# A change to a kernel

A Trainium2 kernel in raw Bass. Each change is traced through the code before it is run; then its result is given, and at the end why.

## The inputs

From the reference program:

~~~python
kernel_name = 'mk_cond_seq_d1_seqx_r2_45b632'
~~~

The reference program's inputs, by name, type and shape:

~~~text
x: float32 [2, 2048, 512]
cond_1024: float32 [2, 512]
L0_cond_Wqkv: float32 [512, 1536]
L0_cond_Wproj: float32 [512, 512]
L0_cond_bproj: float32 [512]
L0_cond_W1: float32 [512, 2048]
L0_cond_b1: float32 [2048]
L0_cond_W2: float32 [2048, 512]
L0_cond_b2: float32 [512]
L0_cond_g1: float32 [512]
L0_cond_be1: float32 [512]
L0_cond_g2: float32 [512]
L0_cond_be2: float32 [512]
L0_cond_Wada: float32 [512, 3072]
L0_cond_bada: float32 [3072]
~~~

## The kernel

This version passes the check below. Parts that the changes do not touch are left out, as marked.

~~~python
from contextlib import ExitStack
import concourse.bass as bass
from concourse import mybir
F32 = mybir.dt.float32
F32R = mybir.dt.float32r
BF16 = mybir.dt.bfloat16
ACT = mybir.ActivationFunctionType
ALU = mybir.AluOpType
AX = mybir.AxisListType
P = 128
BATCH, SEQ, D = 2, 2048, 512
HEADS, HD = 16, 32
HID = 4 * D
TOK = BATCH * SEQ
KT = D // P
HT = HID // P
CH = 512
NCH = TOK // CH
TT = CH // P
GH = P // HD
NG = BATCH * HEADS // GH
KEYT = SEQ // P
QC = SEQ // CH
SCALE = float(HD) ** -0.5
EPS = 1e-5
NEG = -1e30
LOWEST = -3e38
# ... lines 28 to 30 left out
def raw(ap):
    return ap.bitcast(F32)
def terms(a_hi, a_lo, b_hi, b_lo):
    return ((a_hi, b_hi), (a_lo, b_hi), (a_hi, b_lo))
def await_count(eng, carrier, sem, value):
    eng.wait_ge(sem, value)
    eng.sem_inc(carrier, 1)
class Common:
    def __init__(self, nc, ctx):
        def sb(name, shape, dt=F32):
            return ctx.enter_context(nc.sbuf_tensor(name, shape, dt))
        def dram(name, shape):
            return nc.dram_tensor(name, shape, F32, kind="Internal").ap()
        self.ident = sb("ident", [P, P])
# ... lines 45 to 47 left out
        self.ones = sb("ones", [P, P])
        self.vcol = sb("vcol", [P, V_ROWS])
        self.cond_t = sb("cond_t", [P, KT, BATCH])
        self.mod = sb("mod", [P, BATCH, 24])
        self.aff1 = sb("aff1", [P, BATCH, 2, KT])
        self.aff2 = sb("aff2", [P, BATCH, 2, KT])
# ... lines 54 to 60 stand in the diff
def wave(eng, body, pairs, last_differs=True):
    with eng.Fori(0, pairs - 1) as i:
        for u in range(2):
            body(2 * i + u, u, True)
    for u in range(2):
        body(2 * (pairs - 1) + u, u, u == 0)
def newton_rstd(nc, dve, link, ve, sd, r, t):
    link(nc.vector.reciprocal(r, sd))
    link(nc.vector.tensor_tensor(t, r, r, ALU.mult))
    link(nc.vector.tensor_tensor(t, t, ve, ALU.mult))
    link(nc.vector.tensor_scalar(t, t, -0.5, 1.5, ALU.mult, ALU.add))
    link(nc.vector.tensor_tensor(r, r, t, ALU.mult))
def phase_qkv(nc, K, x, cond, wada, bada, vecs, wqkv):
    with ExitStack() as ctx:
        def sb(name, shape, dt=F32):
            return ctx.enter_context(nc.sbuf_tensor(name, shape, dt))
        def pb(name, shape):
            return ctx.enter_context(nc.psum_tensor(name, shape, F32))
        def sem(name):
            return ctx.enter_context(nc.semaphore(name))
# ... lines 81 to 128 left out
        qk_stored = [sem(f"a_{n}_stored") for n in "qk"]
        v_stored = sem("a_v_stored")
        chain = sem("a_dve_chain")
        held = sem("a_wait_carrier")
        block = ctx.enter_context(nc.Block())
        @block.sync
        def _(sp):
            sp.dma_start(cnd[:, 0, :], cond).then_inc(v_loaded, 16)
            for at, v in vecs:
                n = v.shape[0] // P
                sp.dma_start(vrow[at:at + n, :], v.rearrange("(t p) -> t p", p=P)).then_inc(v_loaded, 16)
# ... lines 140 to 142 left out
            with nc.sync.Fori(0, NCH // 2) as i:
                for u in range(2):
                    n = 2 * i + u
                    await_count(sp, held, x_free, n + 1)
                    sp.dma_start(xs[:, u, :, :],
                                 x[bass.ds(n * CH, CH), :].rearrange("(t p) d -> p t d", p=P)).then_inc(x_loaded[u], 16)
        @block.gpsimd
        def _(pool):
            nc.gpsimd.memset(K.ident[:, :], 0.0).then_inc(c_ready, 1)
# ... lines 152 to 154 left out
            nc.gpsimd.memset(K.ones[:, :], 1.0).then_inc(c_ready, 1)
# ... lines 156 to 163 left out
        def _(act):
            act.wait_ge(v_loaded, 16 * (1 + len(vecs)))
            nc.scalar.activation(cnd[:, 1, :], cnd[:, 0, :], ACT.Exp, scale=-1.0).then_inc(silu_e, 1)
            act.wait_ge(w_loaded, 16 * KT)
            for t in range(KT):
                nc.scalar.activation(w_hi[:, t, :], w_raw[:, t, :], ACT.Copy).then_inc(w_hi_ready, 1)
# ... lines 170 to 172 left out
            def body(n, u, more):
                if more:
                    std(n + 1)
                for j in range(2 * KT):
                    act.wait_ge(acc_ready, NT * n + j + 1 + 1)
                    nc.scalar.activation(st_hi[:, j // KT, j % KT, :], acc[j % 4][:, :], ACT.Copy).then_inc(hi_ready, 1)
# ... lines 179 to 184 left out
                for half in range(2):
                    act.wait_ge(qk_stored[half], 32 * (n + 1))
                act.wait_ge(v_stored, 16 * (n + 1))
            def store_qk(n, half):
                act.wait_ge(acc_free, NT * n + KT * (half + 1) + 4)
                for part, st in enumerate((st_hi, st_lo)):
                    act.dma_start(K.qk[half, part, :, bass.ds(n * CH, CH)].rearrange("(t p) n -> p t n", p=P),
                                  raw(st[:, half, :, :])).then_inc(qk_stored[half], 16)
# ... lines 193 to 195 left out
        def _(dve):
# ... lines 197 to 204 left out
            nc.vector.tensor_tensor(cnd[:, 2, :], cnd[:, 1, :], cnd[:, 0, :], ALU.mult).then_inc(silu_r, 1)
# ... lines 206 to 218 left out
            for t in range(KT):
                dve.wait_ge(w_hi_ready, t + 1)
                nc.vector.tensor_tensor(w_lo[:, t, :], w_raw[:, t, :], raw(w_hi[:, t, :]), ALU.subtract).then_inc(w_split, 1)
            dve.sem_inc(x_free, 2)
            dve.sem_inc(tp_free, 2)
            dve.sem_inc(acc_free, 4)
            base = links[0]
            CHAINS = 7
            def norm(n, u):
                at = [0]
                def lk(ins):
                    at[0] += 1
                    ins.then_inc(chain, 1)
                    dve.wait_ge(chain, n * CHAINS + base + at[0])
# ... lines 233 to 236 left out
                dve.sem_inc(held, 1)
# ... lines 238 to 240 left out
                nc.vector.tensor_scalar(ve[:, :], mv[:, :, 1], EPS, None, ALU.add).then_inc(var_ready, 1)
# ... lines 242 to 244 left out
                for t in range(TT):
                    nc.vector.tensor_scalar(xn[:, t, :], xs[:, u, t, :], mv[:, t, 0:1], rstd[:, t:t + 1],
                                            ALU.subtract, ALU.mult).then_inc(xn_ready, 1)
                dve.wait_ge(xn_ready, TT * (n + 1))
                dve.sem_inc(x_free, 1)
            def modulate(n, u, t):
                b = n // (NCH // BATCH)
                dve.wait_ge(tp_ready, n * KT + t + 1 + 1)
                nc.vector.tensor_scalar(y32[:, t % 2, :], tp[t % 2][:, :], aff(b, 0, t), aff(b, 1, t),
                                        ALU.mult, ALU.add).then_inc(tp_free, 1)
# ... lines 255 to 257 left out
                nc.vector.tensor_tensor(xm_lo[:, u, t, :], y32[:, t % 2, :], raw(xm_hi[:, u, t, :]),
                                        ALU.subtract).then_inc(xm_ready, 1)
            def aff(b, which, t):
                if isinstance(b, int):
                    return K.aff1[:, b, which, t:t + 1]
                return K.aff1[:, bass.ds(b, 1), which, t:t + 1]
            def body(n, u, more):
                if more:
                    norm(n + 1, 1 - u)
                    dve.wait_ge(acc_ready, NT * n + 1)
                for j in range(NT):
                    if more and 0 <= j - AHEAD < KT:
                        modulate(n + 1, 1 - u, j - AHEAD)
                    if j < 2 * KT:
                        dve.wait_ge(hi_ready, 2 * KT * n + j + 1)
                        nc.vector.tensor_tensor(st_lo[:, j // KT, j % KT, :], acc[j % 4][:, :],
                                                raw(st_hi[:, j // KT, j % KT, :]), ALU.subtract).then_inc(acc_free, 1)
# ... lines 275 to 279 left out
                dve.sem_inc(v_ready, 1)
# ... lines 281 to 285 left out
        def _(pe):
            pe.wait_ge(c_ready, 9)
            pe.wait_ge(v_loaded, 16 * (1 + len(vecs)))
            nc.tensor.transpose(misc[:, 0:V_ROWS], vrow[:, :], K.ident[0:V_ROWS, 0:V_ROWS]).then_inc(small_pe, 1)
            pe.wait_ge(silu_r, 1)
            pe.wait_ge(small_dve, 1)
            for t in range(KT):
                ins = nc.tensor.transpose(misc[:, 64 + t * BATCH:64 + (t + 1) * BATCH], cnd[:, 2, t * P:(t + 1) * P],
                                          K.ident[0:BATCH, 0:BATCH])
# ... lines 295 to 302 left out
            pe.sem_inc(tp_ready, 1)
            pe.sem_inc(acc_ready, 1)
            def turn(n, t):
                pe.wait_ge(tp_free, n * KT + t + 1)
                if t == 0:
                    pe.wait_ge(xn_ready, TT * (n + 1))
                for s in range(TT):
                    ins = nc.tensor.transpose(tp[t % 2][:, s * P:(s + 1) * P], xn[:, s, t * P:(t + 1) * P], K.ident[:, :])
                ins.then_inc(tp_ready, 1)
            def body(n, u, more):
                pe.wait_ge(xm_ready, 2 * KT * (n + 1))
                for j in range(NT):
                    if more and 0 <= j - AHEAD < KT:
                        turn(n + 1, j - AHEAD)
                    pe.wait_ge(acc_free, NT * n + j + 1)
                    for t in range(KT):
                        if j < 2 * KT:
                            cols = slice(j * P, (j + 1) * P)
                            ops = terms(w_hi[:, t, cols], w_lo[:, t, cols], xm_hi[:, u, t, :], xm_lo[:, u, t, :])
                        else:
                            cols = slice((j - 2 * KT) * P, (j - 2 * KT + 1) * P)
                            ops = terms(xm_hi[:, u, t, cols], xm_lo[:, u, t, cols], w_hi[:, t, 2 * D:], w_lo[:, t, 2 * D:])
                        for k, (a, b) in enumerate(ops):
                            ins = nc.tensor.matmul(acc[j % 4][:, :], a, b, start=(t == 0 and k == 0),
                                                   stop=(t == KT - 1 and k == 2))
                    ins.then_inc(acc_ready, 1)
            for t in range(KT):
                turn(0, t)
            pe.wait_ge(w_split, KT)
# ... lines 332 to 375 stand in the diff
        def pb(name, shape):
            return ctx.enter_context(nc.psum_tensor(name, shape, F32))
        def sem(name):
# ... lines 379 to 401 stand in the diff
        m_ready = sem("b_m_ready")
        m_stored = sem("b_m_stored")
        mx_ready = sem("b_mx_ready")
        mx_free = sem("b_mx_free")
        mcol_ready = sem("b_mcol_ready")
        st_ready = sem("b_st_ready")
        exp_done = sem("b_exp_done")
        pv_done = sem("b_pv_done")
# ... lines 410 to 417 stand in the diff
        block = ctx.enter_context(nc.Block())
        def st_count(g, pairs):
            return 2 * L.NS * g + pairs + 1
        def exp_count(g, pairs):
            return 2 * L.NS * g + pairs + 2
        def pv_count(g, steps):
# ... lines 424 to 431 stand in the diff
                    body(2 * i + u, u, True)
            body(NG - 2, 0, True)
            body(NG - 1, 1, False)
        @block.sync
# ... lines 436 to 520 stand in the diff
            per_group(nc.sync, body)
        @block.gpsimd
        def _(pool):
# ... lines 524 to 622 stand in the diff
            pe.sem_inc(st_ready, 1)
# ... lines 624 to 708 stand in the diff
        def sb(name, shape, dt=F32):
            return ctx.enter_context(nc.sbuf_tensor(name, shape, dt))
        def pb(name, shape):
            return ctx.enter_context(nc.psum_tensor(name, shape, F32))
        def sem(name):
            return ctx.enter_context(nc.semaphore(name))
# ... lines 715 to 756 left out
        o_free = sem("p_o_free")
# ... lines 758 to 772 left out
        held = sem("c_wait_carrier")
        block = ctx.enter_context(nc.Block())
        @block.sync
        def _(sp):
            sp.dma_start(bias[:, :], bproj.rearrange("(a n) -> a n", a=1)).then_inc(w_loaded, 16)
            sp.dma_start(w_raw[:, :, :], wproj.rearrange("(t p) n -> p t n", p=P)).then_inc(w_loaded, 16)
            with nc.sync.Fori(0, NCH // 2) as i:
                for u in range(2):
                    n = 2 * i + u
                    b = n // (NCH // BATCH)
                    await_count(sp, held, o_free, n + 1)
                    sp.dma_start(o_in[:, u, :, :],
                                 K.o[bass.ds(b * KT, KT), :, bass.ds((n % (NCH // BATCH)) * CH, CH)].rearrange("g p n -> p g n")).then_inc(o_loaded[u], 16)
                    await_count(sp, held, x_free, n + 1)
                    sp.dma_start(xs[:, u, :, :],
                                 x[bass.ds(n * CH, CH), :].rearrange("(t p) d -> p t d", p=P)).then_inc(x_loaded[u], 16)
        @block.gpsimd
        def _(pool):
            pool.dma_start(ada[:, :, :], wada[:, M0 * P:M1 * P].rearrange("(t p) n -> p t n", p=P)).then_inc(ada_loaded, 16)
            def body(n, u):
                for t in range(KT):
# ... lines 794 to 796 left out
                    nc.gpsimd.tensor_tensor(o_lo[:, t, :], o_in[:, u, t, :], raw(o_hi[:, t, :]), ALU.subtract).then_inc(lo_ready, 1)
                pool.wait_ge(lo_ready, KT * (n + 1))
                pool.sem_inc(o_free, 1)
            pool.sem_inc(o_free, 2)
# ... lines 801 to 804 left out
        def _(act):
            act.wait_ge(w_loaded, 32)
            nc.scalar.activation(bias_hi[:, :], bias[:, :], ACT.Copy).then_inc(w_hi_ready, 1)
            nc.scalar.activation(w_hi[:, :, :], w_raw[:, :, :], ACT.Copy).then_inc(w_hi_ready, 1)
            def high(n, u):
                act.wait_ge(o_loaded[u], 16 * (n // 2) + 16)
                act.wait_ge(acc_ready, TT * n + 1)
                for t in range(KT):
                    nc.scalar.activation(o_hi[:, t, :], o_in[:, u, t, :], ACT.Copy).then_inc(hi_ready, 1)
            def body(n, u, more):
# ... lines 815 to 822 left out
                for hl, t in enumerate((xm_hi, xm_lo)):
                    act.dma_start(K.xm2[hl, :, bass.ds(n * CH, CH)].rearrange("(t p) n -> p t n", p=P),
                                  raw(t[:, :, :])).then_inc(xm_stored, 16)
                act.wait_ge(x2_stored[u], 16 * (n // 2) + 16)
                act.sem_inc(x_free, 1)
                act.wait_ge(xm_stored, 32 * (n + 1))
                act.sem_inc(xm_free, 1)
            act.sem_inc(x_free, 2)
            act.sem_inc(xm_free, 1)
# ... lines 832 to 834 left out
        def _(dve):
# ... lines 836 to 869 left out
            def body(n, u, more):
                at = [0]
# ... lines 872 to 913 left out
        def _(pe):
# ... lines 915 to 928 left out
            def project(n):
                for s in range(TT):
# ... lines 931 to 933 left out
                    cols = slice(s * P, (s + 1) * P)
# ... lines 935 to 952 left out
def phase_mlp(nc, K, w1, w2, b2, out):
    with ExitStack() as ctx:
        def sb(name, shape, dt=F32):
            return ctx.enter_context(nc.sbuf_tensor(name, shape, dt))
        def pb(name, shape):
            return ctx.enter_context(nc.psum_tensor(name, shape, F32))
        def sem(name):
            return ctx.enter_context(nc.semaphore(name))
# ... lines 961 to 996 left out
        held = sem("m_wait_carrier")
        block = ctx.enter_context(nc.Block())
        @block.sync
        def _(sp):
# ... lines 1001 to 1015 left out
        def _(pool):
            pass
        @block.scalar
        def _(act):
            act.wait_ge(b_loaded, 16)
            nc.scalar.activation(bias_hi[:, :], bias[:, :], ACT.Copy).then_inc(bias_ready, 1)
            for i in range(2 * NP):
                act.wait_ge(w_loaded, 16 * (i + 1))
                dst = (w1_hi if i % 2 == 0 else w2_hi)[:, i // 2, :, :]
# ... lines 1025 to 1035 left out
        def _(dve):
# ... lines 1037 to 1061 left out
        def _(pe):
# ... lines 1063 to 1065 left out
            def multiply(n, j):
# ... lines 1067 to 1072 left out
                for s in range(TT):
                    cols = slice(s * P, (s + 1) * P)
# ... lines 1075 to 1084 left out
            with nc.tensor.Fori(0, NCH) as n:
                pe.wait_ge(xm_loaded, 16 * (n + 1))
                for j in range(HT + LAG):
                    if j < HT:
                        pe.wait_ge(hid_free, HT * n + j + 1)
                        cols = slice((j % KT) * P, (j % KT + 1) * P)
# ... lines 1091 to 1103 left out
        K = Common(nc, ctx)
# ... lines 1105 to 1115 left out
def kernel(**inputs):
# ... lines 1117 to 1122 left out
    for name in _INS:
        a = _np.ascontiguousarray(inputs[name])
        arrays[f"in_{name}_dram"] = a
        args.append(nc.dram_tensor(f"in_{name}_dram", a.shape, _mybir.dt.from_np(a.dtype), kind="ExternalInput").ap())
    for i, (shape, dtype) in enumerate(_OUTS):
        dt = _mybir.dt.from_np(_np.dtype(dtype))
        args.append(nc.dram_tensor(f"out_{i}_dram", shape, dt, kind="ExternalOutput").ap())
# ... lines 1130 to 1132 left out
~~~

## The check

Each version is built for the chip and then run in the instruction-level simulator with its race detector on. The run must end, and the outputs must be finite and agree with the reference within bounds. A version can fail by a data race, a semaphore race, a deadlock, NaN or inf, wrong values, a read of memory that it has not written, or a refusal by the build. The simulator fills memory that was never written with NaN and refuses most reads of bytes that still belong to an earlier tile. The race detector takes semaphore waits and drains, with what follows from them, as order. Queue order serves between TensorE's matmuls and transposes, except in the row-tile case below; on another engine it does not order a compute instruction's write after an earlier compute instruction's read, whatever the distance. It also counts as data races, when nothing orders them, two engines on one PSUM bank and 32-partition quadrant, reads included; two matmuls from different row tiles of one tiling mode into one bank and quadrant; and two Pool instructions in which different Q7 cores both read or both write the same 16 partitions, the cores being counted from each operand's start partition. A wait on an engine's compute instruction covers its earlier compute instructions. Most reads of SBUF or PSUM bytes last written under another tensor's name are refused, padding included.

## Change 1, to the kernel above

~~~diff
--- before.py
+++ after.py
@@ -54,7 +54,7 @@
         self.gate = sb("gate", [P, 2, BATCH, D])
         self.qk = dram("qk_scratch", (2, 2, D, TOK))
         self.v = dram("v_scratch", (TOK, D))
-        self.m = dram("m_scratch", (NG, 2, GH * KEYT, P))
+        self.m = dram("m_scratch", (QC, 2, GH * CH))
         self.o = dram("o_scratch", (NG, P, SEQ))
         self.x2 = dram("x2_scratch", (TOK, D))
         self.xm2 = dram("xm2_scratch", (2, D, TOK))
@@ -332,44 +332,74 @@
             wave(nc.tensor, body, NCH // 2)
 class Plan:
     def __init__(self):
-        self.steps = [(c, kt) for c in range(QC) for kt in range((c + 1) * TT)]
+        self.order = list(range(QC))[::-1]
+        self.steps = [(pos, kt) for pos, c in enumerate(self.order) for kt in range((c + 1) * TT)]
         self.NS = len(self.steps)
-        self.first = [self.steps.index((c, 0)) for c in range(QC)]
-        self.last = [self.steps.index((c, (c + 1) * TT - 1)) for c in range(QC)]
-        self.jobs = [(h, qt, kc, min(CH, (qt + 1) * P - kc * CH))
-                     for h in range(GH) for qt in range(KEYT) for kc in range(qt // TT + 1)]
-        self.NJ = len(self.jobs)
-        self.JOBS = self.NJ + 2
-        self.adds, done = [], 0
+        self.last = [self.steps.index((pos, (c + 1) * TT - 1)) for pos, c in enumerate(self.order)]
+        LATER = 3
+        self.batch = [[(pos, h, t, kc, min(CH, (c * TT + t + 1) * P - kc * CH))
+                       for kc in range(c + 1)[::-1] for h in range(GH) for t in range(TT)]
+                      for pos, c in enumerate(self.order)]
+        self.opening = self.batch[0] + [0]
+        self.items = []
+        for pos in (*range(1, QC), 0):
+            start = len(self.items)
+            self.items += self.batch[pos]
+            if pos != 1:
+                self.items.insert(start + (LATER if pos else 0), (pos or QC) - 1)
+        self.items.append(0)
+        self.NI = len(self.items)
+        DIRECT = 4
+        self.adds, self.opens, done, held = [], set(), 0, None
         self.released = []
-        for s, (c, kt) in enumerate(self.steps):
-            if c >= 1 and kt >= 2:
+        for s, (pos, kt) in enumerate(self.steps):
+            if self.direct(s, DIRECT):
+                self.released.append(done)
+                continue
+            if kt == 1:
+                self.released.append(done + 1)
+            else:
                 done += 1
                 self.adds.append(s)
-            self.released.append(done + 1 if c >= 1 and kt == 1 else done)
+                self.released.append(done)
         self.NA = done
-        weight = [CH - max(0, kt - c * TT) * P for c, kt in self.steps]
-        FROM, TO = 2, self.NS - 4
+        weight = [self.width(s) for s in range(self.NS)]
+        FROM, TO = 1, self.NS - 4
         span = sum(weight[FROM:TO])
-        cost = sum(w + 64 for *_, w in self.jobs)
-        self.jobs_at, at, spent, passed = [[] for _ in self.steps], 0, 0, 0
+        price = [P if isinstance(it, int) else it[4] + 64 for it in self.items]
+        total, spent, at, passed = sum(price), 0, 0, 0
+        self.items_at = [[] for _ in self.steps]
         for s in range(FROM, TO):
             passed += weight[s]
-            while at < self.NJ and (spent + (self.jobs[at][3] + 64) / 2) * span <= passed * cost:
-                self.jobs_at[s].append(at)
-                spent += self.jobs[at][3] + 64
+            while at < self.NI - 1 and (spent + price[at] / 2) * span <= passed * total:
+                self.items_at[s].append(at)
+                spent += price[at]
                 at += 1
-        while at < self.NJ:
-            self.jobs_at[TO - 1].append(at)
-            at += 1
-        self.turns_at = TO + 1
+        self.items_at[TO - 1] += range(at, self.NI - 1)
+        self.items_at[TO + 1].append(self.NI - 1)
+    def direct(self, s, every=4):
+        pos, kt = self.steps[s]
+        return pos == QC - 1 or kt % every == 0
     def mid(self, s):
-        c, kt = self.steps[s]
-        return max(0, kt - c * TT) * P
+        pos, kt = self.steps[s]
+        return max(0, kt - self.order[pos] * TT) * P
+    def width(self, s):
+        return CH - self.mid(s)
+    def stream(self, s, more):
+        if s >= self.NS:
+            return []
+        return [i for i in self.items_at[s] if more or self.group(0, i) == 0]
+    def group(self, g, i):
+        it = self.items[i]
+        return g + (1 if (it if isinstance(it, int) else it[0]) == 0 else 0)
+    def through(self, pos):
+        return self.items.index(self.batch[pos][-1]) + 1
 def phase_attention(nc, K):
     L = Plan()
     ROWS, MROWS = 3 * HD, 3 * HD + 2
     BUF = 4
+    INV = 4
+    MROW = GH * TT
     with ExitStack() as ctx:
         def sb(name, shape, dt=F32):
             return ctx.enter_context(nc.sbuf_tensor(name, shape, dt))
@@ -379,23 +409,22 @@
             return ctx.enter_context(nc.semaphore(name))
         k_st = sb("k_st", [P, 2, GH, SEQ], F32R)
         q_st = sb("q_st", [P, 2, GH, CH], F32R)
-        qx_st = sb("qx_st", [P, 2, SEQ], F32R)
+        qx_st = sb("qx_st", [P, 2, GH, CH], F32R)
         v_sb = sb("v_sb", [P, 2, KEYT, P])
         prob = sb("prob", [P, BUF, GH, CH])
         psum_k = sb("psum_k", [P, 2, GH, CH])
-        rinv = sb("rinv", [P, CH])
+        o_raw = sb("o_raw", [P, 2, 2, CH])
         o_sb = sb("o_sb", [P, 2, CH])
-        part = sb("part", [P, GH, KEYT, QC])
-        mcol = sb("mcol", [P, GH * KEYT])
-        m_hi = sb("m_hi", [GH * KEYT // 2, 2, P], F32R)
-        m_lo = sb("m_lo", [GH * KEYT // 2, 2, P], F32R)
+        part = sb("part", [P, 2, MROW, QC])
+        mcol = sb("mcol", [P, 2, MROW])
+        m_hi = sb("m_hi", [MROW, 2, P], F32R)
+        m_lo = sb("m_lo", [MROW, 2, P], F32R)
         st = [pb(f"st{i}", [P, 2, CH]) for i in range(2)]
         mx = [pb(f"mx{i}", [P, CH]) for i in range(2)]
         o_ps = pb("o_ps", [P, CH])
         r_ps = pb("r_ps", [P, CH])
         ones_ready = sem("b_ones_ready")
-        part_ready = sem("b_part_ready")
-        k_loaded = [[sem(f"b_k_loaded{u}{h}") for h in range(GH)] for u in range(2)]
+        k_loaded = [[sem(f"b_k_loaded{u}{kc}") for kc in range(QC)] for u in range(2)]
         v_loaded = [sem(f"b_v_loaded{u}") for u in range(2)]
         q_loaded = [sem(f"b_q_loaded{u}") for u in range(2)]
         qx_loaded = [sem(f"b_qx_loaded{u}") for u in range(2)]
@@ -410,8 +439,9 @@
         pool_added = sem("b_pool_added")
         dve_added = sem("b_dve_added")
         o_ready = sem("b_o_ready")
-        o_free = sem("b_o_free")
-        rinv_ready = sem("b_rinv_ready")
+        o_copied = sem("b_o_copied")
+        inverted = sem("b_inverted")
+        o_done = sem("b_o_done")
         o_stored = [sem(f"b_o_stored{u}") for u in range(2)]
         o_sb_free = sem("b_o_sb_free")
         held = sem("b_wait_carrier")
@@ -424,8 +454,12 @@
             return L.NS * g + steps + BUF
         def add_count(g, n):
             return L.NA * g + n + L.NA
-        def o_reuse(g, c):
-            return QC * g + 1 + (2 if c == 3 else 0)
+        def item_count(g, n):
+            return len(L.opening) + L.NI * g + n
+        def slot(i):
+            return (len(L.opening) + i) % 2
+        def o_reuse(g, pos):
+            return QC * g + 1 + (1 if pos == 2 else 0)
         def per_group(eng, body):
             with eng.Fori(0, NG // 2 - 1) as i:
                 for u in range(2):
@@ -436,85 +470,84 @@
         def _(sp):
             def place(g):
                 return g // (HEADS // GH), g % (HEADS // GH)
-            def load_k(g, u, h):
+            def load_k(g, u, kc):
                 b, gg = place(g)
+                cols = slice(kc * CH, (kc + 1) * CH)
                 for row, hl in enumerate((0, 1, 0)):
-                    sp.dma_start(raw(k_st[row * HD:(row + 1) * HD, u, h, :]),
-                                 K.qk[1, hl, bass.ds(gg * P + h * HD, HD), bass.ds(b * SEQ, SEQ)]).then_inc(k_loaded[u][h], 16)
-            def load_qx(g, h):
+                    sp.dma_start(raw(k_st[row * HD:(row + 1) * HD, u, :, cols]),
+                                 K.qk[1, hl, bass.ds(gg * P, P), bass.ds(b * SEQ + kc * CH, CH)]
+                                 .rearrange("(h r) n -> r h n", r=HD)).then_inc(k_loaded[u][kc], 16)
+            def load_queries(g, pos, dst, loaded):
                 b, gg = place(g)
                 for row, hl in enumerate((0, 0, 1)):
-                    sp.dma_start(raw(qx_st[row * HD:(row + 1) * HD, h % 2, :]),
-                                 K.qk[0, hl, bass.ds(gg * P + h * HD, HD), bass.ds(b * SEQ, SEQ)]).then_inc(qx_loaded[h % 2], 16)
+                    sp.dma_start(raw(dst[row * HD:(row + 1) * HD, pos % 2, :, :]),
+                                 K.qk[0, hl, bass.ds(gg * P, P), bass.ds(b * SEQ + L.order[pos] * CH, CH)]
+                                 .rearrange("(h r) n -> r h n", r=HD)).then_inc(loaded[pos % 2], 16)
+            def load_qx(g, pos):
+                load_queries(g, pos, qx_st, qx_loaded)
             def load_v(g, u):
                 b, gg = place(g)
                 sp.dma_start(v_sb[:, u, :, :],
                              K.v[bass.ds(b * SEQ, SEQ), bass.ds(gg * P, P)].rearrange("(t p) d -> p t d", p=P)).then_inc(v_loaded[u], 16)
-            def load_q(g, c):
-                b, gg = place(g)
-                for row, hl in enumerate((0, 0, 1)):
-                    sp.dma_start(raw(q_st[row * HD:(row + 1) * HD, c % 2, :, :]),
-                                 K.qk[0, hl, bass.ds(gg * P, P), bass.ds(b * SEQ + c * CH, CH)]
-                                 .rearrange("(h r) n -> r h n", r=HD)).then_inc(q_loaded[c % 2], 16)
-                m = K.m[g, :, :, :] if isinstance(g, int) else K.m[bass.ds(g, 1), :, :, :].rearrange("g a r n -> (g a) r n")
-                sp.dma_start(raw(q_st[ROWS:MROWS, c % 2, :, :]),
-                             m.rearrange("a (h c t) n -> a h c (t n)", h=GH, c=QC)[:, :, c, :]).then_inc(q_loaded[c % 2], 16)
-            def store_m(g):
-                await_count(sp, held, m_ready, 4 * (g + 1))
-                for half in range(2):
-                    rows = slice(half * GH * KEYT // 2, (half + 1) * GH * KEYT // 2)
-                    for hl, t in enumerate((m_hi, m_lo)):
-                        dst = K.m[g, hl, rows, :] if isinstance(g, int) else K.m[bass.ds(g, 1), hl, rows, :].rearrange("g r n -> (g r) n")
-                        sp.dma_start(dst, raw(t[:, half, :])).then_inc(m_stored, 16)
-                await_count(sp, held, m_stored, 64 * (g + 1))
-            def store_o(g, c):
-                await_count(sp, held, rinv_ready, 2 * (QC * g + c + 1))
-                dst = K.o[g, :, c * CH:(c + 1) * CH] if isinstance(g, int) else \
-                    K.o[bass.ds(g, 1), :, c * CH:(c + 1) * CH].rearrange("g r n -> (g r) n")
-                sp.dma_start(dst, o_sb[:, c % 2, :]).then_inc(o_stored[c % 2], 16)
-            def stored_o(g, c):
-                await_count(sp, held, o_stored[c % 2], 16 * (2 * g + c // 2 + 1))
+            def store_m_load_q(g, pos):
+                load_queries(g, pos, q_st, q_loaded)
+                await_count(sp, held, m_ready, 2 * (QC * g + pos + 1))
+                for hl, t in enumerate((m_hi, m_lo)):
+                    sp.dma_start(K.m[pos, hl, :].rearrange("(r n) -> r n", n=P), raw(t[:, pos % 2, :])).then_inc(m_stored, 16)
+                await_count(sp, held, m_stored, 32 * (QC * g + pos + 1) + 64)
+                sp.dma_start(raw(q_st[ROWS:MROWS, pos % 2, :, :]),
+                             K.m[pos, :, :].rearrange("a (h n) -> a h n", h=GH)).then_inc(q_loaded[pos % 2], 16)
+            def jobs_done(g, pos):
+                await_count(sp, held, mx_ready, item_count(g, L.through(pos)))
+            def steps_done(g, pos):
+                await_count(sp, held, st_ready, st_count(g, 2 * (L.last[pos] + 1)))
+            def store_o(g, pos):
+                await_count(sp, held, o_done, QC * g + pos + 1 + 2)
+                c = L.order[pos]
+                sp.dma_start(K.o[bass.ds(g, 1), :, c * CH:(c + 1) * CH].rearrange("g r n -> (g r) n"),
+                             o_sb[:, pos % 2, :]).then_inc(o_stored[pos % 2], 16)
+            def stored_o(g, pos):
+                await_count(sp, held, o_stored[pos % 2], 16 * (2 * g + pos // 2 + 1))
                 sp.sem_inc(o_sb_free, 1)
-            for h in range(GH):
-                load_k(0, 0, h)
-                if h < 2:
-                    load_qx(0, h)
+            sp.sem_inc(m_stored, 64)
+            load_qx(0, 0)
+            for kc in range(QC)[::-1]:
+                load_k(0, 0, kc)
+            load_qx(0, 1)
             load_v(0, 0)
-            for h in range(2, GH):
-                await_count(sp, held, mx_ready, (h - 1) * L.NJ // GH)
-                load_qx(0, h)
-            store_m(0)
-            load_q(0, 0)
+            await_count(sp, held, mx_ready, len(L.batch[0]))
+            load_qx(0, 2)
+            store_m_load_q(0, 0)
             def body(g, u, more):
-                await_count(sp, held, st_ready, st_count(g, 0))
-                load_q(g, 1)
                 if more:
-                    for h in range(2):
-                        load_qx(g + 1, h)
-                        load_k(g + 1, 1 - u, h)
-                    for h in range(2, GH):
-                        load_k(g + 1, 1 - u, h)
+                    await_count(sp, held, st_ready, st_count(g, 0))
+                    for kc in range(QC)[::-1]:
+                        load_k(g + 1, 1 - u, kc)
                     await_count(sp, held, pv_done, pv_count(g, 0))
                     load_v(g + 1, 1 - u)
-                await_count(sp, held, st_ready, st_count(g, 2 * (L.last[0] + 1)))
-                load_q(g, 2)
+                jobs_done(g, 1)
+                load_qx(g, 3)
+                store_m_load_q(g, 1)
+                jobs_done(g, 2)
+                if more:
+                    load_qx(g + 1, 0)
+                steps_done(g, 0)
+                store_m_load_q(g, 2)
                 store_o(g, 0)
-                await_count(sp, held, st_ready, st_count(g, 2 * (L.last[1] + 1)))
-                load_q(g, 3)
+                jobs_done(g, 3)
+                if more:
+                    load_qx(g + 1, 1)
                 stored_o(g, 0)
-                if more:
-                    await_count(sp, held, mx_ready, L.JOBS * (g + 1) + L.NJ // GH)
-                    load_qx(g + 1, 2)
+                steps_done(g, 1)
+                store_m_load_q(g, 3)
                 store_o(g, 1)
                 if more:
-                    await_count(sp, held, mx_ready, L.JOBS * (g + 1) + 2 * L.NJ // GH)
-                    load_qx(g + 1, 3)
+                    jobs_done(g, 0)
+                    load_qx(g + 1, 2)
+                    steps_done(g, 2)
+                    store_m_load_q(g + 1, 0)
                 stored_o(g, 1)
                 store_o(g, 2)
-                if more:
-                    store_m(g + 1)
-                    await_count(sp, held, st_ready, st_count(g, 2 * (L.last[2] + 1)))
-                    load_q(g + 1, 0)
                 stored_o(g, 2)
                 store_o(g, 3)
                 stored_o(g, 3)
@@ -524,99 +557,118 @@
             nc.gpsimd.memset(raw(k_st[ROWS:MROWS, :, :, :]), 1.0).then_inc(ones_ready, 1)
             pool.sem_inc(pool_added, L.NA)
             def body(g, u, more):
-                n = 0
-                for s in L.adds:
-                    c, kt = L.steps[s]
+                for n, s in enumerate(L.adds):
+                    pos, kt = L.steps[s]
                     m = L.mid(s)
-                    n += 1
-                    dst = psum_k[:, c % 2, 0:GH - 1, m:]
+                    dst = psum_k[:, pos % 2, 0:GH - 1, m:]
                     pool.wait_ge(exp_done, exp_count(g, 2 * s + 2))
                     if kt == 2:
-                        pool.wait_ge(o_ready, o_reuse(g, c))
+                        pool.wait_ge(o_ready, o_reuse(g, pos))
                         src = prob[:, (s - 1) % BUF, 0:GH - 1, m:]
                     else:
-                        pool.wait_ge(pool_added, add_count(g, n - 1))
+                        pool.wait_ge(pool_added, add_count(g, n))
                         src = dst
                     nc.gpsimd.tensor_tensor(dst, src, prob[:, s % BUF, 0:GH - 1, m:], ALU.add).then_inc(pool_added, 1)
             per_group(nc.gpsimd, body)
         @block.scalar
         def _(act):
             act.sem_inc(exp_done, 2)
+            act.sem_inc(o_done, 2)
+            act.sem_inc(o_copied, 1)
+            def exps(g, s):
+                m = L.mid(s)
+                act.wait_ge(pv_done, pv_count(g, s + 1 - BUF))
+                n = L.released[s - BUF] if s >= BUF else L.released[s - BUF] - L.NA
+                act.wait_ge(pool_added, add_count(g, n))
+                act.wait_ge(dve_added, add_count(g, n))
+                for p in range(2):
+                    act.wait_ge(st_ready, st_count(g, 2 * s + p + 1))
+                    nc.scalar.activation(prob[:, s % BUF, 2 * p:2 * p + 2, m:], st[p][:, :, m:], ACT.Exp,
+                                         scale=SCALE).then_inc(exp_done, 1)
+            def copy(g, pos):
+                act.wait_ge(pv_done, pv_count(g, L.last[pos] + 1))
+                act.wait_ge(o_done, QC * g + pos + 1)
+                nc.scalar.activation(o_raw[:, pos % 2, 0, :], o_ps[:, :], ACT.Copy).then_inc(o_copied, 1)
+                act.wait_ge(o_ready, QC * g + pos + 1 + 1)
+                nc.scalar.activation(o_raw[:, pos % 2, 1, :], r_ps[:, :], ACT.Copy).then_inc(o_copied, 1)
             def body(g, u, more):
-                for s in range(L.NS):
-                    m = L.mid(s)
-                    for p in range(2):
-                        if p == 0:
-                            act.wait_ge(pv_done, pv_count(g, s + 1 - BUF))
-                            n = L.released[s - BUF] if s >= BUF else L.released[s - BUF] - L.NA
-                            act.wait_ge(pool_added, add_count(g, n))
-                            act.wait_ge(dve_added, add_count(g, n))
-                        act.wait_ge(st_ready, st_count(g, 2 * s + p + 1))
-                        nc.scalar.activation(prob[:, s % BUF, 2 * p:2 * p + 2, m:], st[p][:, :, m:], ACT.Exp,
-                                             scale=SCALE).then_inc(exp_done, 1)
+                for s in range(1, L.NS + 1):
+                    if s < L.NS:
+                        exps(g, s)
+                    elif more:
+                        exps(g + 1, 0)
+                    if s - 1 in L.last:
+                        copy(g, L.last.index(s - 1))
+            exps(0, 0)
             per_group(nc.scalar, body)
         @block.vector
         def _(dve):
             dve.sem_inc(dve_added, L.NA)
             dve.sem_inc(mx_free, 2)
-            dve.sem_inc(o_free, 1)
-            nc.vector.memset(part[:, :, :, :], LOWEST).then_inc(part_ready, 1)
-            dve.wait_ge(part_ready, 1)
-            def job(g, j):
-                h, qt, kc, w = L.jobs[j]
-                dve.wait_ge(mx_ready, L.JOBS * g + j + 1)
-                nc.vector.tensor_reduce(part[:, h, qt, kc:kc + 1], mx[j % 2][:, 0:w], AX.X, ALU.max).then_inc(mx_free, 1)
-            def turns(g):
-                dve.wait_ge(mx_free, L.JOBS * g + L.NJ + 2)
-                nc.vector.tensor_reduce(mcol[:, :], part[:, :, :, :].rearrange("p h q k -> p (h q) k"),
-                                        AX.X, ALU.max).then_inc(mcol_ready, 1)
-                for half in range(2):
-                    j = L.NJ + half
-                    dve.wait_ge(mx_ready, L.JOBS * g + j + 1)
-                    m = mx[j % 2][0:GH * KEYT // 2, 0:P]
-                    nc.vector.tensor_scalar(m_hi[:, half, :], m, -1.0, None, ALU.mult).then_inc(m_ready, 1)
-                    dve.wait_ge(m_ready, 4 * g + 2 * half + 1)
-                    nc.vector.scalar_tensor_tensor(out=m_lo[:, half, :], in0=m, scalar=-1.0, in1=raw(m_hi[:, half, :]),
-                                                   op0=ALU.mult, op1=ALU.subtract).then_inc(m_ready, 1)
-                    dve.wait_ge(m_ready, 4 * g + 2 * half + 2)
-                    dve.sem_inc(mx_free, 1)
-            def finish(g, c):
-                dve.wait_ge(o_ready, QC * g + c + 1 + 1)
-                nc.vector.reciprocal(rinv[:, :], r_ps[:, :]).then_inc(rinv_ready, 1)
-                dve.wait_ge(rinv_ready, 2 * (QC * g + c) + 1)
-                dve.wait_ge(o_sb_free, QC * g + c + 1)
-                nc.vector.tensor_tensor(o_sb[:, c % 2, :], o_ps[:, :], rinv[:, :], ALU.mult).then_inc(rinv_ready, 1)
-                dve.wait_ge(rinv_ready, 2 * (QC * g + c) + 2)
-                dve.sem_inc(o_free, 1)
+            def item(g, pre, it, bank):
+                if isinstance(it, int):
+                    return turn(g, pre, it, bank)
+                pos, h, t, kc, w = it
+                dve.wait_ge(mx_ready, pre + 1)
+                nc.vector.tensor_reduce(part[:, pos % 2, h * TT + t, kc:kc + 1], mx[bank][:, 0:w], AX.X, ALU.max).then_inc(mx_free, 1)
+                if it is L.batch[pos][-1]:
+                    dve.wait_ge(mx_free, pre + 1 + 2)
+                    nc.vector.tensor_reduce(mcol[:, pos % 2, :], part[:, pos % 2, :, 0:L.order[pos] + 1],
+                                            AX.X, ALU.max).then_inc(mcol_ready, 1)
+            def turn(g, pre, pos, bank):
+                n = QC * g + pos
+                dve.wait_ge(mx_ready, pre + 1)
+                dve.wait_ge(m_stored, 32 * n + 32)
+                m = mx[bank][0:MROW, 0:P]
+                nc.vector.tensor_scalar(m_hi[:, pos % 2, :], m, -1.0, None, ALU.mult).then_inc(m_ready, 1)
+                dve.wait_ge(m_ready, 2 * n + 1)
+                nc.vector.scalar_tensor_tensor(out=m_lo[:, pos % 2, :], in0=m, scalar=-1.0, in1=raw(m_hi[:, pos % 2, :]),
+                                               op0=ALU.mult, op1=ALU.subtract).then_inc(m_ready, 1)
+                dve.wait_ge(m_ready, 2 * n + 2)
+                dve.sem_inc(mx_free, 1)
+            def invert(g, pos, j):
+                r = o_raw[:, pos % 2, 1, j * CH // INV:(j + 1) * CH // INV]
+                dve.wait_ge(o_copied, 2 * (QC * g + pos) + 2 + 1)
+                nc.vector.reciprocal(r, r).then_inc(inverted, 1)
+            def finish(g, pos):
+                dve.wait_ge(inverted, INV * (QC * g + pos + 1))
+                dve.wait_ge(o_sb_free, QC * g + pos + 1)
+                nc.vector.tensor_tensor(o_sb[:, pos % 2, :], o_raw[:, pos % 2, 0, :], o_raw[:, pos % 2, 1, :],
+                                        ALU.mult).then_inc(o_done, 1)
             def add(g, s):
-                c, kt = L.steps[s]
                 if s not in L.adds:
                     return
-                m, n = L.mid(s), L.adds.index(s) + 1
-                dst = psum_k[:, c % 2, GH - 1, m:]
+                pos, kt = L.steps[s]
+                m, n = L.mid(s), L.adds.index(s)
+                dst = psum_k[:, pos % 2, GH - 1, m:]
                 dve.wait_ge(exp_done, exp_count(g, 2 * s + 2))
                 if kt == 2:
-                    dve.wait_ge(o_ready, o_reuse(g, c))
+                    dve.wait_ge(o_ready, o_reuse(g, pos))
                     src = prob[:, (s - 1) % BUF, GH - 1, m:]
                 else:
-                    dve.wait_ge(dve_added, add_count(g, n - 1))
+                    dve.wait_ge(dve_added, add_count(g, n))
                     src = dst
                 nc.vector.tensor_tensor(dst, src, prob[:, s % BUF, GH - 1, m:], ALU.add).then_inc(dve_added, 1)
             def body(g, u, more):
-                for s in range(L.NS + 2):
-                    if s - 2 in L.last:
-                        finish(g, L.last.index(s - 2))
-                    if more and s < L.NS:
-                        for j in L.jobs_at[s]:
-                            job(g + 1, j)
-                        if s == L.turns_at:
-                            turns(g + 1)
-                    if 1 <= s <= L.NS:
-                        add(g, s - 1)
+                for s in range(1, L.NS + 2):
+                    for pos in range(QC - 1):
+                        j = s - 2 - L.last[pos]
+                        if 0 <= j < INV:
+                            invert(g, pos, j)
+                        if j == INV:
+                            finish(g, pos)
+                    items = L.stream(s, more)
+                    for i in items[:2]:
+                        item(L.group(g, i), item_count(g, i), L.items[i], slot(i))
+                    add(g, s - 1)
+                    for i in items[2:]:
+                        item(L.group(g, i), item_count(g, i), L.items[i], slot(i))
+                for j in range(INV):
+                    invert(g, QC - 1, j)
+                finish(g, QC - 1)
             dve.sem_inc(o_sb_free, 2)
-            for j in range(L.NJ):
-                job(0, j)
-            turns(0)
+            for j, it in enumerate(L.opening):
+                item(0, j, it, j % 2)
             per_group(nc.vector, body)
         @block.tensor
         def _(pe):
@@ -624,85 +676,90 @@
             pe.sem_inc(pv_done, BUF)
             pe.sem_inc(o_ready, 1)
             pe.wait_ge(ones_ready, 1)
-            def job(g, u, j):
-                h, qt, kc, w = L.jobs[j]
-                if j % (L.NJ // GH) == 0:
-                    pe.wait_ge(k_loaded[u][h], 48 * (g // 2 + 1))
-                    pe.wait_ge(qx_loaded[h % 2], 48 * (2 * g + h // 2 + 1))
-                pe.wait_ge(mx_free, L.JOBS * g + j + 1)
-                out = mx[j % 2]
-                diagonal = (qt + 1) * P <= (kc + 1) * CH
-                ins = nc.tensor.matmul(out[:, 0:w], qx_st[0:ROWS, h % 2, qt * P:(qt + 1) * P],
+            def item(g, u, pre, it, bank):
+                pe.wait_ge(mx_free, pre + 1)
+                out = mx[bank]
+                if isinstance(it, int):
+                    pe.wait_ge(mcol_ready, QC * g + it + 1)
+                    nc.tensor.transpose(out[0:MROW, 0:P], mcol[:, it % 2, :], K.ident[:, :]).then_inc(mx_ready, 1)
+                    return
+                pos, h, t, kc, w = it
+                if it is L.batch[pos][0]:
+                    pe.wait_ge(qx_loaded[pos % 2], 48 * (2 * g + pos // 2 + 1))
+                if pos == 0 and h == t == 0:
+                    pe.wait_ge(k_loaded[u][kc], 48 * (g // 2 + 1))
+                diagonal = kc == L.order[pos]
+                ins = nc.tensor.matmul(out[:, 0:w], qx_st[0:ROWS, pos % 2, h, t * P:(t + 1) * P],
                                        k_st[0:ROWS, u, h, kc * CH:kc * CH + w], start=True, stop=not diagonal)
                 if diagonal:
                     ins = nc.tensor.matmul(out[:, w - P:w], K.ident_bf[:, :], K.mask_qk[:, :], start=False, stop=True)
                 ins.then_inc(mx_ready, 1)
-            def turns(g):
-                pe.wait_ge(mcol_ready, g + 1)
-                for half in range(2):
-                    j = L.NJ + half
-                    pe.wait_ge(mx_free, L.JOBS * g + j + 1)
-                    nc.tensor.transpose(mx[j % 2][0:GH * KEYT // 2, 0:P], mcol[:, half * GH * KEYT // 2:(half + 1) * GH * KEYT // 2],
-                                        K.ident[:, :]).then_inc(mx_ready, 1)
-            def scores(g, u, s):
-                c, kt = L.steps[s]
+            def stream_item(g, u, i):
+                mine = L.group(0, i) == 0
+                item(L.group(g, i), u if mine else 1 - u, item_count(g, i), L.items[i], slot(i))
+            def scores(g, u, s, between=lambda p: None):
+                pos, kt = L.steps[s]
                 m = L.mid(s)
+                masked = kt >= L.order[pos] * TT
                 if kt == 0:
-                    pe.wait_ge(q_loaded[c % 2], 64 * (2 * g + c // 2 + 1))
+                    pe.wait_ge(q_loaded[pos % 2], 64 * (2 * g + pos // 2 + 1))
                 for p in range(2):
                     pe.wait_ge(exp_done, exp_count(g, 2 * s + p - 1))
                     for h in (2 * p, 2 * p + 1):
                         out = st[p][:, h % 2, :]
                         ins = nc.tensor.matmul(out[:, m:], k_st[0:MROWS, u, h, kt * P:(kt + 1) * P],
-                                               q_st[0:MROWS, c % 2, h, m:], start=True, stop=kt < c * TT)
-                        if kt >= c * TT:
+                                               q_st[0:MROWS, pos % 2, h, m:], start=True, stop=not masked)
+                        if masked:
                             ins = nc.tensor.matmul(out[:, m:m + P], K.ident_bf[:, :], K.mask_kq[:, :], start=False, stop=True)
                     ins.then_inc(st_ready, 1)
+                    between(p)
             def product(g, u, s):
-                c, kt = L.steps[s]
+                pos, kt = L.steps[s]
                 m = L.mid(s)
-                end = s == L.last[c]
+                end = s == L.last[pos]
                 if s == 0:
                     pe.wait_ge(v_loaded[u], 16 * (g // 2 + 1))
                 if kt == 0:
-                    pe.wait_ge(o_free, QC * g + c + 1)
+                    pe.wait_ge(o_copied, 2 * (QC * g + pos) + 1)
                 pe.wait_ge(exp_done, exp_count(g, 2 * s + 2))
                 for h in range(GH):
                     rows = slice(h * HD, (h + 1) * HD)
                     ins = nc.tensor.matmul(o_ps[rows, m:], v_sb[:, u, kt, rows], prob[:, s % BUF, h, m:],
                                            start=(kt == 0), stop=end)
-                if c == 0 or kt == 0:
+                if L.direct(s):
                     for h in range(GH):
                         ins = nc.tensor.matmul(r_ps[h * HD:(h + 1) * HD, m:], K.ones[:, 0:HD], prob[:, s % BUF, h, m:],
                                                start=(kt == 0), stop=end)
                 ins.then_inc(pv_done, 1)
-                if end and c == 0:
+                if end and pos == QC - 1:
                     pe.wait_ge(pv_done, pv_count(g, s + 1))
                     pe.sem_inc(o_ready, 1)
-            def total(g, c):
-                n = L.adds.index(L.last[c]) + 1
+            def total(g, pos):
+                n = L.adds.index(L.last[pos]) + 1
                 pe.wait_ge(pool_added, add_count(g, n))
                 pe.wait_ge(dve_added, add_count(g, n))
                 for h in range(GH):
-                    ins = nc.tensor.matmul(r_ps[h * HD:(h + 1) * HD, :], K.ones[:, 0:HD], psum_k[:, c % 2, h, :],
+                    ins = nc.tensor.matmul(r_ps[h * HD:(h + 1) * HD, :], K.ones[:, 0:HD], psum_k[:, pos % 2, h, :],
                                            start=False, stop=True)
                 ins.then_inc(o_ready, 1)
             def body(g, u, more):
-                for s in range(L.NS + 2):
-                    if s - 2 in L.last[1:]:
+                for s in range(1, L.NS + 1):
+                    if s - 2 in L.last[:-1]:
                         total(g, L.last.index(s - 2))
+                    items = L.stream(s, more)
+                    def between(p):
+                        for i in items[p:p + 1]:
+                            stream_item(g, u, i)
                     if s < L.NS:
-                        scores(g, u, s)
-                        if more:
-                            for j in L.jobs_at[s]:
-                                job(g + 1, 1 - u, j)
-                            if s == L.turns_at:
-                                turns(g + 1)
-                    if 1 <= s <= L.NS:
-                        product(g, u, s - 1)
-            for j in range(L.NJ):
-                job(0, 0, j)
-            turns(0)
+                        scores(g, u, s, between)
+                    elif more:
+                        scores(g + 1, 1 - u, 0)
+                    product(g, u, s - 1)
+                    for i in items[2:]:
+                        stream_item(g, u, i)
+            for j, it in enumerate(L.opening):
+                item(0, 0, j, it, j % 2)
+            scores(0, 0, 0)
             per_group(nc.tensor, body)
 def phase_project(nc, K, x, wada, wproj, bproj):
     with ExitStack() as ctx:
~~~

### Trace

1. Hunks in order.
- `self.m` becomes (4, 2, 2048), with one DRAM slot per chunk position.
- `Plan`: chunks run in order 3,2,1,0. One item list holds max jobs and turns. `direct` steps add to `r_ps` on PE.
- Buffers: `qx_st` is per chunk, `o_raw` replaces `rinv`, and `part`, `mcol`, `m_hi`, `m_lo` get two slots by `pos % 2`.
- Semaphores: `k_loaded` is per kc. `o_copied`, `inverted`, `o_done` are new. `part_ready`, `o_free`, `rinv_ready` go.
- SP: loads and stores are resequenced around `jobs_done`, `steps_done`, `store_m_load_q`.
- Pool: slots by `pos`, fewer adds. ACT: `exps` runs one step ahead, and `copy` drains `o_ps` and `r_ps`.
- DVE: `item`, `turn`, `invert`, `finish`. PE: `item`, `between`, and `scores` one step ahead.

2. Plan by hand. Steps are 16+12+8+4, so NS=40 and `last`=[15,27,35,39]. Batches hold 64, 48, 32 and 16 jobs. `opening` has 65 items. `items` are batch 1 (0..47), batch 2 with turn 1 at index 51, batch 3 with turn 2 at 84, turn 3 at 98, batch 0 of the next group, then turn 0 at 163, so NI=164. The order is the same on PE and DVE, since both call `stream` and take two items before the rest. With `more` false the filter removes only a suffix, so the numbering stays dense.

3. mx banks. `slot(i)` is (65+i)%2, and 164 is even, so parity matches `pre` in every group. PE waits `mx_free >= pre+1`, with 2 preset: item `pre-2` is released. A job increments once at its reduce, and a turn once after `dve.wait_ge(m_ready, 2 * n + 2)`. The two engines do not meet on a bank.

4. Can `part`, no longer memset to LOWEST, be read unwritten? The final reduce reads `0:L.order[pos] + 1`, and the batch writes every kc of that range for all 16 rows; `mx_free >= pre+3` covers them. Are later writes to the slot ordered after that read, given that DVE queue order does not suffice? PE waits `mcol_ready` before the transpose, and DVE waits on that transpose's `mx_ready` in `turn`. Turn 1 (51) precedes batch 3, turn 2 precedes batch 0, turn 3 precedes the next batch 1, and turn 0 precedes the next batch 2. The same chain guards `mcol`, whose reader is that transpose.

5. `m_hi`/`m_lo` slots. `turn` n waits `m_stored >= 32n+32`. With 64 preset, n=2 asks 96, which is store 0 complete. Could store 1 supply those counts? SP waits `32*(n+1)+64` before issuing the next store, so no other increments meet it.

6. `K.m` and `q_st`. The store is [16,128] with row h*4+t, giving h*512+t*128+n; the load as [2,4,512] matches columns of chunk c. The load follows the full `m_stored`. Slot counts are 3*16+16=64, as `scores` asks. Overwriting: pos 2 follows `steps_done(g,0)`, pos 3 follows `steps_done(g,1)`, next pos 0 follows `steps_done(g,2)`. Pos 1 in the last group lacks the `st_ready` wait, but `jobs_done(g, 1)` is on a PE item issued after the previous group's scores, so it covers them. `K.m[pos]` is rewritten a group later, after those scores have consumed the load.

7. `qx_st` and `k_st`. `load_qx(g,3)` follows the jobs of pos 1, next pos 0 those of pos 2, next pos 1 those of pos 3, next pos 2 those of next pos 0. Counts 48*(2g+pos//2+1) fit. K for g+1 waits all scores of g-1, and the items of g-1 end at step 37, before its last scores. PE waits each kc in batch 0, first job h=t=0; later batches follow.

8. Row sums. `direct` takes kt%4==0 and all of pos 3. The remaining kt 1,2,3,5,... go to `psum_k`; kt=2 sums prob of s-1 and s at m=0, so every column is written. Each key is counted once. `released` at kt=1 is `done+1`, the add that reads it. For s<4, `released[s-4]` is NA, minus NA gives the previous group's complete count. `o_reuse`: pos 0 and 1 ask 4g+1, pos 2 asks 4g+2, meaning total(g,0). The slot's reader has finished.

9. `o_ps`/`r_ps`. `total(pos)` stands at step last+2, ahead of `product(last+1)`, whose start=True would clear `r_ps`. That product waits `o_copied >= 2n+1`: with 1 preset, both copies of every earlier chunk. ACT's second copy waits `o_ready >= n+2`. For pos 3, `pe.wait_ge(pv_done...)` precedes the increment. Thus PE writes and ACT reads of one bank are ordered.

10. `o_raw`, `o_sb`. Copy n waits `o_done >= n+1` with 2 preset: finish n-2. `invert` waits both copies (2n+3), in place on quarters; `finish` waits 4(n+1). Pos 0 inverts at 17..20 and finishes at 21; pos 1 finishes at 33; pos 2 at 41, the last trip of `range(1, NS + 2)`; pos 3 after it. `store_o` asks n+3. All four finishes run, in order.

11. Does the resequencing deadlock? Total price is 80384 over span 15616. Turn 1 lands at step 10 (needed by 16), turn 2 at 18 (needed by 28), turn 3 near 19 or 20 (needed by 36), turn 0 at 37 (needed by `scores(g+1,0)` at 40). SP before the pos 1 load waits only batch 1. It passes `load_qx(g+1,0)` before `store_o(g,0)`, so DVE can work on to step 21. Before `store_m_load_q(g+1,0)` it waits finish 1 (step 33), batch 0 (by 35) and scores 35. None needs step 40. DVE's `invert` at last+2 needs `total`, which needs DVE's add at last+1, earlier in its loop. ACT issues `exps(last+1)` before its blocking copy, so PE's scores(last+2) can go. No cycle appears.

12. Space and legality. `o_raw` adds 6 KiB over `rinv`, `part` shrinks, and the rest keeps its size; the phase is near 175 KiB plus Common's roughly 12, below the ≈208 usable KiB that the Trainium skill's SBUF page gives. PSUM stays at 4+2+1+1 banks. Pool touches only SBUF. ACT and DVE read PSUM as fp32, and each DVE operation takes at most one PSUM tensor, the limit on the Trainium skill's PSUM page.

13. Weighing. No place stayed open. The riskiest new access is `product` at kt==0 clearing `r_ps` while ACT may still read it; `pe.wait_ge(o_copied, 2 * (QC * g + pos) + 1)` closes it. Next is slot reuse of `part`, closed by the turn's `mx_ready`. Remaining risk is an ordering missed among the many waits. The forecast is a pass.

Verdict before the run: it passes the check (chance of passing: 84 in 100).

### Result

The version passed the check.

## Why change 1 passed

A near version deadlocked:

~~~text
DeadlockException: Deadlock detected!
simulate(): machine quiescent with 6 timeline(s) still parked — deadlock:
  Core 0: DVE waits for PE, PE waits for DVE.
  The program has branches, so an instruction said to be still to come may never run.
  Core 0: DVE is stuck at I-7857 (EventSemaphore, just before kernel.py:623): b_mx_ready (Sem145) is 1311 and must be >= 1315. PE I-12715 (Matmult, kernel.py:684) would add 1, but comes 1 instruction after I-12714, where PE is stuck.
[cut]
~~~

From that version to this one:

~~~diff
--- before.py
+++ after.py
@@ -347,5 +347,5 @@
             self.items += self.batch[pos]
             if pos != 1:
-                self.items.insert(start + LATER, (pos or QC) - 1)
+                self.items.insert(start + (LATER if pos else 0), (pos or QC) - 1)
         self.items.append(0)
         self.NI = len(self.items)
~~~

The easiest place to break is the item numbering in the last group. `stream` drops an item when `more` is false unless `self.group(0, i) == 0`, yet DVE and PE count items by fixed index through `item_count`. The rule comes from the code: the kept items must form a prefix.

Here `(LATER if pos else 0)` puts turn 3 at index 98, right after batch 3 and before the next group's batch 0. Dropping 99 to 163 leaves 0 to 98 unbroken.

The near version's `start + LATER` puts turn 3 at 101, behind three batch 0 jobs. In earlier groups these run. In group 7 (NG is 8) they are dropped while turn 3 stays. `mx_ready` then stands at 65 + 164·7 + 98 = 1311, and turn 3 waits for 65 + 164·7 + 101 + 1 = 1315. Both numbers are in the message. PE, before the matching transpose, would wait for `mx_free` to reach the same 1315, while the preset 2 and 1311 releases give 1313. So each engine waits for the other, as the message says. That the parked PE wait is this one is likely; the message does not print its semaphore.

On a chip. No chip run of this version is shown, and a pass in the simulator leaves that open.

The trace in hindsight. The forecast was right. Step 2 decided it: turn 3 at 98, and "the filter removes only a suffix, so the numbering stays dense". That clause is exactly what the near version violates, though step 13 ranked other accesses as riskier.

Step 12 is false at "the rest keeps its size": `mcol` goes from 64 to 32 floats per partition, 256 to 128 bytes. Its "roughly 12" KiB for Common rests partly on left-out lines.

Step 11 is false at "waits only batch 1": with `more` true SP first also waits for the previous group's scores and products, through `st_count(g, 0)` and `pv_count(g, 0)`, and the load of the two max rows waits for turn 1 through `m_ready`. PE issues those scores and products before batch 1, and turn 1 does not wait for this load, so the conclusion stands.

The price 80384, the span 15616 and the turn steps 10, 18 and 37 recount correctly; turn 3 falls at step 20. The pass settles, for the simulator, the orderings that step 13 left as remaining risk.

To carry over. Where a software pipeline filters a fixed item list in its last group but numbers items by list index, check that the kept items form a prefix, and work out the semaphore counts for that last group.
